# A change to a kernel

A Trainium2 kernel in raw Bass. Each change is traced through the code before it is run; then its result is given, and at the end why.

## The inputs

From the reference program:

~~~python
kernel_name = 'mk_adaln_ffn_d1_seqx_r4_ea4fd5'
_drawn_inputs = setup_inputs
def setup_inputs(seed: int=0):
    np.random.seed(seed)
    _w = jnp.asarray
    def _rec_inputs():
        import jax
        import jax.numpy as jnp
        _rk = jax.random.key(seed)
        x = -0.000125 + 0.9999 * jax.random.normal(jax.random.fold_in(_rk, 1), (32, 64, 1024), jnp.float32)
        _lenS = 64 - jax.random.randint(jax.random.fold_in(_rk, 7), (32,), 0, max(1, 64 // 4) + 1, jnp.int32)
        _lenS2 = 64 - jax.random.randint(jax.random.fold_in(_rk, 8), (32,), 0, max(1, 64 // 4) + 1, jnp.int32)
        itok_B_0_7 = jax.random.randint(jax.random.fold_in(_rk, 11), (32,), 0, 8, jnp.int32)
        return (x, itok_B_0_7)
    x, itok_B_0_7 = _rec_inputs()
    def _L0_cond_setup():
        import jax, jax.numpy as jnp
        import numpy as np
        TOP_K = 2
        LANG_BIAS = 5.0
        SCALING = 32.0 / 16.0
        LANGUAGE_PAD_ID = -1
        key = jax.random.key(seed)
        ks = jax.random.split(key, 6)
        B, T, D, O, E, R = (4, 512, 1024, 1024, 8, 16)
        x = jax.random.normal(ks[0], (B, T, D), dtype=jnp.float32)
        language_ids = jax.random.randint(ks[1], (B,), 0, E).astype(jnp.int64)
        W = jax.random.normal(ks[2], (O, D), dtype=jnp.float32) * (1.0 / np.sqrt(D))
        Wr = jax.random.normal(ks[3], (E, D), dtype=jnp.float32) * (1.0 / np.sqrt(D))
        A = jax.random.normal(ks[4], (E, R, D), dtype=jnp.float32) * (1.0 / np.sqrt(D))
        Bm = jax.random.normal(ks[5], (O, R), dtype=jnp.float32) * 0.0
        Bm = jnp.broadcast_to(Bm, (E, O, R)) + jax.random.normal(ks[5], (E, O, R), dtype=jnp.float32) * 0.02
        return {'x': x, 'language_ids': language_ids, 'W': W, 'Wr': Wr, 'A': A, 'B': Bm}
    _L0_cond_all = _L0_cond_setup()
    _L0_cond_in = {k: v for k, v in _L0_cond_all.items() if k in ('W', 'Wr', 'A', 'B')}
    del _L0_cond_all
    def _L0_ffn_setup():
        import jax, jax.numpy as jnp
        import numpy as np
        OUT, IN, RANK = (1024, 1024, 256)
        B, T = (4, 1024)
        key = jax.random.key(seed)
        kx, ku, ks, kv = jax.random.split(key, 4)
        x = jax.random.normal(kx, (B, T, IN), dtype=jnp.float32)
        U = jax.random.normal(ku, (OUT, RANK), dtype=jnp.float32) / np.sqrt(OUT)
        S = jax.random.uniform(ks, (RANK,), dtype=jnp.float32, minval=0.1, maxval=10.0)
        S = jnp.sort(S)[::-1]
        V = jax.random.normal(kv, (IN, RANK), dtype=jnp.float32) / np.sqrt(IN)
        return {'x': x, 'U': U, 'S': S, 'V': V}
    _L0_ffn_all = _L0_ffn_setup()
    _L0_ffn_in = {k: v for k, v in _L0_ffn_all.items() if k in ('U', 'S', 'V')}
    del _L0_ffn_all
    return {'x': x, 'itok_B_0_7': itok_B_0_7, 'L0_cond_W': _L0_cond_in['W'], 'L0_cond_Wr': _L0_cond_in['Wr'], 'L0_cond_A': _L0_cond_in['A'], 'L0_cond_B': _L0_cond_in['B'], 'L0_ffn_U': _L0_ffn_in['U'], 'L0_ffn_S': _L0_ffn_in['S'], 'L0_ffn_V': _L0_ffn_in['V']}
def setup_inputs(seed=0):
    import zlib
    import numpy as np
    out = dict(_drawn_inputs(seed))
    spreads = {}
    factors = {'L0_cond_Wr': 4.052}
    for name, (base, spread) in spreads.items():
        noise = np.random.default_rng([zlib.crc32(name.encode()), seed]).standard_normal(out[name].shape)
        drawn = base * np.exp(spread * noise) if base else spread * noise
        out[name] = jnp.asarray(drawn.astype(out[name].dtype))
    for name, factor in factors.items():
        out[name] = (out[name] * factor).astype(out[name].dtype)
    return out
~~~

## The kernel

This version passes the check below. Parts that the changes do not touch are left out, as marked.

~~~python
from contextlib import ExitStack
import concourse.bass as bass
from concourse import mybir
F32 = mybir.dt.float32
F32R = mybir.dt.float32r
I32 = mybir.dt.int32
U32 = mybir.dt.uint32
ALU = mybir.AluOpType
ACT = mybir.ActivationFunctionType
LANG_BIAS = 5.0
SCALING = 32.0 / 16.0
def adaln_ffn(nc, xt, x, ids, VW, W, AW, B, U, S, out):
    P = 128
    TILES, _, DC, _ = xt.shape
    D = DC * P
    E = 8
    ER = AW.shape[2] - E
    R = ER // E
    OC, _, HQ = W.shape
    O = OC * P
    RANK = U.shape[1] * P
    MC = RANK // P
    BANK = 512
    HALF = D // BANK
    CPB = BANK // P
    LOG = ER
    Z0 = ER + E
    COLS = ER + E + RANK
    MH = HQ // P
    WRING = 4
    XTR = 4
    XR = 6
    GATE_STEPS = 7
    FINS = 4
    assert ER == P and O == D and DC == 2 * MH and RANK * 2 == BANK and COLS <= BANK
    x_v = x.rearrange("(g p) d -> g p d", p=P)
    out_v = out.rearrange("b t d -> (b t) d").rearrange("(g p) d -> g p d", p=P)
    with ExitStack() as ctx:
        def sb(name, shape, dt):
            return ctx.enter_context(nc.sbuf_tensor(name, shape, dt))
        def bank(name):
            return ctx.enter_context(nc.psum_tensor(name, [P, BANK], F32))
        def sem(name):
            return ctx.enter_context(nc.semaphore(name))
        x_all = sb("x_all", [P, XR, D], F32)
        xt_raw = sb("xt_raw", [P, XTR, DC, P], F32)
        xT_hi = sb("xT_hi", [P, 2, DC, P], F32R)
        xT_lo = sb("xT_lo", [P, 2, DC, P], F32R)
        vw_raw = sb("vw_raw", [P, OC, RANK + HQ], F32)
        w_raw = sb("w_raw", [P, OC, HQ], F32)
        w_hi = sb("w_hi", [P, WRING, HQ], F32R)
        w_lo = sb("w_lo", [P, WRING, HQ], F32R)
        v_hi = sb("v_hi", [P, OC, RANK], F32R)
        v_lo = sb("v_lo", [P, OC, RANK], F32R)
        aw_raw = sb("aw_raw", [P, DC, ER + E], F32)
        b_raw = sb("b_raw", [P, OC, ER], F32)
        b_hi = sb("b_hi", [P, OC, ER], F32R)
        b_lo = sb("b_lo", [P, OC, ER], F32R)
        proj_hi = sb("proj_hi", [P, DC, COLS], F32R)
        proj_lo = sb("proj_lo", [P, DC, COLS], F32R)
        u_raw = sb("u_raw", [P, MC, O], F32)
        us_hi = sb("us_hi", [P, MC, O], F32R)
        us_lo = sb("us_lo", [P, MC, O], F32R)
        s_col = sb("s_col", [P, MC], F32)
        bv_hi = sb("bv_hi", [P, RANK], F32R)
        bv_lo = sb("bv_lo", [P, RANK], F32R)
        ident = sb("ident", [P, P], F32)
        zeros = sb("zeros", [P, P], F32R)
        ids_i = sb("ids_i", [P, TILES], I32)
        ids_f = sb("ids_f", [P, TILES], F32)
        iota_e = sb("iota_e", [P, E], F32)
        target = sb("target", [P, TILES, E], F32)
        logit = sb("logit", [P, E], F32)
        top = sb("top", [P, 8], F32)
        top_i = sb("top_i", [P, 8], U32)
        dtop = sb("dtop", [P, 2], F32)
        etop = sb("etop", [P, 2], F32)
        esum = sb("esum", [P, 1], F32)
        rsum = sb("rsum", [P, 1], F32)
        chosen = sb("chosen", [P, 2, E], F32)
        pick = sb("pick", [P, 2, E], F32)
        gate = sb("gate", [P, E], F32)
        gh = sb("gh", [P, ER], F32)
# ... lines 84 to 91 stand in the diff
        zt = bank("zt")
        bv_ps = zt[:, RANK:2 * RANK]
        vw_load = [sem(f"vw_load{k}") for k in range(OC)]
        vw_rest_load = sem("vw_rest_load")
        w_load = [sem(f"w_load{k}") for k in range(OC)]
        aw_load = sem("aw_load")
        b_load = sem("b_load")
        u_load = sem("u_load")
        s_load = sem("s_load")
        ids_load = sem("ids_load")
        xt_load = [sem(f"xt_load{j}") for j in range(XTR)]
        x_load = [sem(f"x_load{j}") for j in range(XR)]
        stored = [sem(f"stored{j}") for j in range(XR)]
# ... lines 105 to 119 left out
        us_lo_done = sem("us_lo_done")
# ... lines 121 to 124 left out
        xt_lo = sem("xt_lo")
        pj_done = sem("pj_done")
        gate_step = sem("gate_step")
        dtop_ready = sem("dtop_ready")
        exp_done = sem("exp_done")
        gh_done = sem("gh_done")
        gt_done = sem("gt_done")
        gt_hi = sem("gt_hi")
        gt_lo = sem("gt_lo")
# ... lines 134 to 147 stand in the diff
        @block.sync
        def _(sp):
            def load_w(k):
                sp.dma_start(w_raw[:, k, :], W[k, :, :]).then_inc(w_load[k], 16)
            def load_xt(t):
                if t >= XTR:
                    sp.wait_ge(xt_lo, t - XTR + 1)
                sp.dma_start(xt_raw[:, t % XTR, :, :], xt[t, :, :, :]).then_inc(xt_load[t % XTR], 16)
            def load_x(t):
# ... lines 157 to 165 stand in the diff
                sp.dma_start(vw_raw[:, k, :], VW[k, :, :]).then_inc(vw_load[k], 16)
            sp.dma_start(ids_i[:, :], ids).then_inc(ids_load, 16)
            load_w(0)
            load_w(1)
            sp.dma_start(aw_raw[:, :, :], AW).then_inc(aw_load, 16)
            load_xt(0)
            load_w(2)
            load_w(3)
            sp.dma_start(b_raw[:, :, :], B).then_inc(b_load, 16)
            for k in range(4, OC):
                load_w(k)
            load_xt(1)
            sp.dma_start(s_col[:, :], S).then_inc(s_load, 16)
            sp.dma_start(u_raw[:, :, :], U).then_inc(u_load, 16)
            for t in range(2, XTR):
                load_xt(t)
            for t in range(XR):
                load_x(t)
# ... lines 184 to 201 stand in the diff
        @block.gpsimd
        def _(pool):
            nc.gpsimd.memset(zeros[:, :].bitcast(F32), 0.0).then_inc(const, 1)
            nc.gpsimd.memset(ident[:, :], 0.0).then_inc(const, 1)
            pool.wait_ge(const, 2)
            nc.gpsimd.affine_select(out=ident[:, :], in_=ident[:, :], compare_op=ALU.not_equal, fill=1.0,
# ... lines 208 to 217 stand in the diff
                nc.tensor.matmul(dst, l_hi, r_hi, start=first, stop=False, skip_group_check=shared)
                nc.tensor.matmul(dst, l_hi, r_lo, start=False, stop=False, skip_group_check=shared)
                return nc.tensor.matmul(dst, l_lo, r_hi, start=False, stop=last, skip_group_check=shared)
            def p_dst(h, m):
                j = MH * h + m
                return fin[j // 2][:, RANK * (j % 2):RANK * (j % 2 + 1)]
            def p_first():
                last = None
                pe.wait_ge(v_hi_done, 1)
                for m in range(MH):
                    if m < 2:
                        pe.wait_ge(w_hi_done, m + 1)
                    cols = slice(m * P, (m + 1) * P)
                    nc.tensor.matmul(p_dst(0, m), w_hi[:, 0, cols], v_hi[:, 0, :], start=False, stop=False,
                                     skip_group_check=True)
                pe.wait_ge(v_lo_done, 1)
                for m in range(MH):
                    cols = slice(m * P, (m + 1) * P)
                    nc.tensor.matmul(p_dst(0, m), w_hi[:, 0, cols], v_lo[:, 0, :], start=False, stop=False,
                                     skip_group_check=True)
                pe.wait_ge(w_lo_done, 1)
                for m in range(MH):
                    cols = slice(m * P, (m + 1) * P)
                    last = nc.tensor.matmul(p_dst(0, m), w_lo[:, 0, cols], v_hi[:, 0, :], start=False, stop=True,
                                            skip_group_check=True)
                last.then_inc(w_used, 1)
            def p_chunk(i):
                h, k = divmod(i, OC)
                pe.wait_ge(w_lo_done, i + 1)
                if h == 0:
                    pe.wait_ge(v_lo_done, k + 1)
                for m in range(MH):
                    cols = slice(m * P, (m + 1) * P)
                    last = triple(p_dst(h, m), w_hi[:, i % WRING, cols], w_lo[:, i % WRING, cols],
                                  v_hi[:, k, :], v_lo[:, k, :], False, True, shared=True)
# ... lines 253 to 307 stand in the diff
                        pe.wait_ge(aw_lo, 1)
                        pe.wait_ge(p_lo, 2)
                    if s == 0 and k in (MH, MH + 2):
                        pe.wait_ge(p_lo, k // 2 + 1)
# ... lines 312 to 335 stand in the diff
                nc.tensor.matmul(fin[n % FINS][:, :].rearrange("p (c n) -> p c n", c=CPB), zeros[:, :],
                                 zero_row, start=True, stop=True)
            p_first()
            for i in range(1, 2 * OC):
                p_chunk(i)
# ... lines 341 to 361 stand in the diff
                h, k = divmod(i, OC)
                if i == 0:
                    nc.scalar.copy(w_hi[:, 0, 0:P], w_chunk(0)[:, 0:P]).then_inc(w_hi_done, 1)
                    act.wait_ge(vw_rest_load, 16)
                    nc.scalar.copy(w_hi[:, 0, P:HQ], w_chunk(0)[:, P:HQ]).then_inc(w_hi_done, 1)
                    return
                if i >= OC:
                    act.wait_ge(w_load[i - OC], 16)
                if i >= WRING:
                    act.wait_ge(w_used, i - WRING + 1)
                nc.scalar.copy(w_hi[:, i % WRING, :], w_chunk(i)).then_inc(w_hi_done, 1)
            def split_v(k):
                act.wait_ge(vw_load[k], 16)
                nc.scalar.copy(v_hi[:, k, :], vw_raw[:, k, 0:RANK]).then_inc(v_hi_done, 1)
            def split_p(b):
                act.wait_ge(w_used, OC if b < 2 else 2 * OC)
                nc.scalar.copy(proj_hi[:, 2 * b:2 * b + 2, Z0:COLS],
                               fin[b][:, :].rearrange("p (c n) -> p c n", c=2)).then_inc(p_hi, 1)
            def split_x(t):
                act.wait_ge(xt_load[t % XTR], 16 * (t // XTR + 1))
                if t >= 2:
                    act.wait_ge(pj_done, t - 1)
                nc.scalar.copy(xT_hi[:, t % 2, :, :], xt_raw[:, t % XTR, :, :]).then_inc(xt_hi, 1)
# ... lines 385 to 403 stand in the diff
            act.wait_ge(const, 3 + E)
            nc.scalar.activation(esum[:, :], iota_e[:, 0:1], ACT.Exp).then_inc(act_warm, 1)
            act.wait_ge(act_warm, 1)
            for i in range(2 * OC):
                if i < OC:
                    split_v(i)
                split_w(i)
                if i == OC + 1:
                    act.wait_ge(aw_load, 16)
                    nc.scalar.copy(proj_hi[:, :, 0:Z0], aw_raw[:, :, :]).then_inc(aw_hi, 1)
                if i == OC + 3:
                    split_p(0)
                    split_p(1)
                if i == OC + 4:
                    split_x(0)
                if i == OC + 6:
                    act.wait_ge(b_load, 16)
                    nc.scalar.copy(b_hi[:, :, :], b_raw[:, :, :]).then_inc(b_hi_done, 1)
# ... lines 422 to 436 stand in the diff
                dve.wait_ge(w_hi_done, i + 2)
                nc.vector.tensor_sub(w_lo[:, i % WRING, :], w_chunk(i),
                                     w_hi[:, i % WRING, :].bitcast(F32)).then_inc(w_lo_done, 1)
            def split_v(k):
                dve.wait_ge(v_hi_done, k + 1)
                nc.vector.tensor_sub(v_lo[:, k, :], vw_raw[:, k, 0:RANK], v_hi[:, k, :].bitcast(F32)).then_inc(v_lo_done, 1)
            def split_p(b):
                dve.wait_ge(p_hi, b + 1)
                nc.vector.tensor_sub(proj_lo[:, 2 * b:2 * b + 2, Z0:COLS],
                                     fin[b][:, :].rearrange("p (c n) -> p c n", c=2),
                                     proj_hi[:, 2 * b:2 * b + 2, Z0:COLS].bitcast(F32)).then_inc(p_lo, 1)
            def scale_u(m):
                dve.wait_ge(us_hi_done, m + 1)
                nc.vector.scalar_tensor_tensor(us_lo[:, m, :], u_raw[:, m, :], s_col[:, m:m + 1],
                                               us_hi[:, m, :].bitcast(F32), ALU.mult, ALU.subtract).then_inc(us_lo_done, 1)
            def make_target():
                dve.wait_ge(ids_load, 16)
                dve.wait_ge(const, 3 + E)
                nc.vector.tensor_copy(ids_f[:, :], ids_i[:, :]).then_inc(setup, 1)
                dve.wait_ge(setup, 1)
                nc.vector.tensor_tensor(
                    target[:, :, :],
                    ids_f[:, :].rearrange("p (t o) -> p t o", o=1).to_broadcast([P, TILES, E]),
# ... lines 460 to 469 stand in the diff
                nc.vector.drain()
                nc.vector.tensor_scalar(dtop[:, :], top[:, 0:2], top[:, 0:1], None, ALU.subtract).then_inc(dtop_ready, 1)
                nc.vector.max_index(top_i[:, :], top[:, :], logit[:, :]).then_inc(gate_step, 1)
                dve.wait_ge(gate_step, n + 3)
                nc.vector.tensor_tensor(chosen[:, :, :],
                                        iota_e[:, :].rearrange("p (o e) -> p o e", o=1).to_broadcast([P, 2, E]),
# ... lines 476 to 482 stand in the diff
                dve.wait_ge(gate_step, n + 4)
                nc.vector.tensor_tensor(pick[:, :, :], chosen[:, :, :],
                                        etop[:, :].rearrange("p (j o) -> p j o", o=1).to_broadcast([P, 2, E]),
                                        ALU.mult).then_inc(gate_step, 1)
                dve.wait_ge(gate_step, n + 6)
# ... lines 488 to 528 stand in the diff
                split_w(i)
                if i == OC:
                    make_target()
                if i == OC + 1:
                    dve.wait_ge(aw_hi, 1)
                    nc.vector.tensor_sub(proj_lo[:, :, 0:Z0], aw_raw[:, :, :],
                                         proj_hi[:, :, 0:Z0].bitcast(F32)).then_inc(aw_lo, 1)
                if i == OC + 3:
                    split_p(0)
                    split_p(1)
            split_p(2)
            split_p(3)
# ... lines 541 to 547 stand in the diff
            dve.wait_ge(bv_hi_done, 1)
            nc.vector.scalar_tensor_tensor(bv_lo[:, :], bv_ps, SCALING, bv_hi[:, :].bitcast(F32),
                                           ALU.mult, ALU.subtract).then_inc(bv_lo_done, 1)
            split_gh(0)
# ... lines 552 to 569 stand in the diff
    from concourse.bass_utils import run_bass_kernel_spmd
    P = 128
    x = np.ascontiguousarray(inputs["x"])
    NB, SEQ, D = x.shape
    TILES, DC = NB * SEQ // P, D // P
    A, Wr, B, U, S, V = (np.asarray(inputs[n]) for n in
                         ("L0_cond_A", "L0_cond_Wr", "L0_cond_B", "L0_ffn_U", "L0_ffn_S", "L0_ffn_V"))
    E, R, _ = A.shape
    O, RANK = V.shape
    OC = O // P
    W = np.asarray(inputs["L0_cond_W"]).reshape(P, OC, D)
    x2 = x.reshape(NB * SEQ, D)
    laid = {
        "xt": x2.reshape(TILES, P, DC, P).transpose(0, 3, 2, 1),
        "x": x2,
        "ids": np.repeat(np.asarray(inputs["itok_B_0_7"]), SEQ).reshape(TILES, P).T,
        "VW": np.concatenate([V.reshape(P, OC, RANK), W[:, :, :D // 2]], axis=2).transpose(1, 0, 2),
        "W": W[:, :, D // 2:].transpose(1, 0, 2),
        "AW": np.concatenate([A.reshape(E * R, D).T, Wr.T], axis=1).reshape(DC, P, E * R + E).transpose(1, 0, 2),
        "B": B.reshape(E, P, O // P, R).transpose(1, 2, 0, 3).reshape(P, O // P, E * R),
        "U": U.reshape(O, RANK // P, P).transpose(2, 1, 0),
        "S": S.reshape(RANK // P, P).T,
# ... lines 592 to 602 left out
~~~

## The check

Each version is built for the chip and then run in the instruction-level simulator with its race detector on. The run must end, and the outputs must be finite and agree with the reference within bounds. A version can fail by a data race, a semaphore race, a deadlock, NaN or inf, wrong values, a read of memory that it has not written, or a refusal by the build. The simulator fills memory that was never written with NaN and refuses most reads of bytes that still belong to an earlier tile.

## Change 1, to the kernel above

~~~diff
--- before.py
+++ after.py
@@ -84,8 +84,15 @@
         ghT_hi = sb("ghT_hi", [P, P], F32R)
         ghT_lo = sb("ghT_lo", [P, P], F32R)
         z_sb = sb("z_sb", [P, RANK], F32)
-        zT_hi = sb("zT_hi", [P, 2, RANK], F32R)
-        zT_lo = sb("zT_lo", [P, 2, RANK], F32R)
+        zs = sb("zs", [P, 5, P], F32)
+        zh = w_hi[:, :, :].rearrange("p c n -> p (c n)")[:, 0:2 * 7 * P].rearrange("p (q j n) -> p q j n", q=2, j=7)
+        zl = w_lo[:, :, :].rearrange("p c n -> p (c n)")[:, 0:2 * 7 * P].rearrange("p (q j n) -> p q j n", q=2, j=7)
+        y = vw_raw[:, :, :].rearrange("p c n -> p (c n)")[:, 0:MC * O].rearrange("p (m o) -> p m o", m=MC)
+        tsum = vw_raw[:, :, :].rearrange("p c n -> p (c n)")[:, MC * O:2 * MC * O].rearrange("p (j n) -> p j n", n=BANK)
+        ups = vw_raw[:, :, :].rearrange("p c n -> p (c n)")[:, 2 * MC * O:2 * MC * O + 3 * BANK].rearrange(
+            "p (j n) -> p j n", n=BANK)
+        th = v_hi[:, :, :].rearrange("p c n -> p (c n)").rearrange("p (j n) -> p j n", n=BANK)
+        tl = v_lo[:, :, :].rearrange("p c n -> p (c n)").rearrange("p (j n) -> p j n", n=BANK)
         pj = [bank("pj0"), bank("pj1")]
         fin = [bank(f"fin{n}") for n in range(FINS)]
         gt = bank("gt")
@@ -134,14 +141,31 @@
         z_done = sem("z_done")
         z_copied = sem("z_copied")
         zt_done = sem("zt_done")
-        zt_hi = sem("zt_hi")
-        zt_lo = sem("zt_lo")
-        fin_done = sem("fin_done")
-        fin_free = sem("fin_free")
+        x22_copied = sem("x22_copied")
+        sums_done = sem("sums_done")
+        za_hi = sem("za_hi")
+        za_lo = sem("za_lo")
+        zb_hi = sem("zb_hi")
+        zb_lo = sem("zb_lo")
+        y_done = sem("y_done")
+        tsum_done = sem("tsum_done")
+        th_done = sem("th_done")
+        tl_done = sem("tl_done")
+        prod = sem("prod")
+        u_copied = sem("u_copied")
+        fin_read = sem("fin_read")
+        side_add = sem("side_add")
+        end_prod = sem("end_prod")
+        end_read = sem("end_read")
         LAST = TILES - 1
-        PIECES = HALF * TILES + 1
-        def fin_bank(i):
-            return fin[i % FINS]
+        PAIRS = TILES // 2
+        SP_PAIRS = PAIRS - 1
+        PRODS = 7
+        READS = 6
+        ADDS = 3
+        bank_a, bank_b, bank_c, bank_d = fin
+        def pj_bank(t):
+            return bank_c if t == 2 else pj[t % 2]
         def w_chunk(i):
             return vw_raw[:, i, RANK:RANK + HQ] if i < OC else w_raw[:, i - OC, :]
         block = ctx.enter_context(nc.Block())
@@ -157,9 +181,11 @@
                 if t >= XR:
                     sp.wait_ge(stored[t % XR], 16 * (t // XR))
                 sp.dma_start(x_all[:, t % XR, :], x_v[t, :, :]).then_inc(x_load[t % XR], 16)
-            def store(t):
-                sp.wait_ge(fin_free, HALF * t + HALF)
-                sp.dma_start(out_v[t, :, :], x_all[:, t % XR, :]).then_inc(stored[t % XR], 16)
+            def store_pair(p):
+                sp.wait_ge(fin_read, READS * p + 6)
+                sp.dma_start(out_v[2 * p, :, :], x_all[:, (2 * p) % XR, :]).then_inc(stored[(2 * p) % XR], 16)
+                sp.wait_ge(side_add, ADDS * p + 3)
+                sp.dma_start(out_v[2 * p + 1, :, :], x_all[:, (2 * p + 1) % XR, :]).then_inc(stored[(2 * p + 1) % XR], 16)
             first = RANK + P
             sp.dma_start(vw_raw[:, 0, 0:first], VW[0, :, 0:first]).then_inc(vw_load[0], 16)
             for k in (1, *range(3, OC)):
@@ -184,18 +210,17 @@
             for s in range(TILES):
                 if s + XTR < TILES:
                     load_xt(s + XTR)
-                if s >= 3 and s - 3 + XR < TILES:
-                    load_x(s - 3 + XR)
-                if s >= 2:
-                    store(s - 2)
-            for n in range(HALF):
-                cols = slice(n * BANK, (n + 1) * BANK)
-                sp.wait_ge(fin_free, HALF * (LAST - 1) + n + 1)
-                sp.dma_start(out_v[LAST - 1, :, cols], x_all[:, (LAST - 1) % XR, cols]).then_inc(stored[(LAST - 1) % XR], 16)
-            for n in range(3):
-                lo, hi = ((0, BANK), (BANK, BANK + BANK // 2), (BANK + BANK // 2, D))[n]
-                sp.wait_ge(fin_free, HALF * LAST + n + 1)
-                sp.dma_start(out_v[LAST, :, lo:hi], x_all[:, LAST % XR, lo:hi]).then_inc(stored[LAST % XR], 16)
+                if s >= 6 and s % 2 == 0:
+                    load_x(s)
+                    load_x(s + 1)
+                if s >= 5 and s % 2 == 1:
+                    store_pair((s - 5) // 2)
+            store_pair(SP_PAIRS - 1)
+            for n in range(5):
+                t, lo, hi = ((LAST - 1, 0, BANK), (LAST - 1, BANK, D), (LAST, 0, BANK),
+                             (LAST, BANK, BANK + BANK // 2), (LAST, BANK + BANK // 2, D))[n]
+                sp.wait_ge(end_read, n + 1)
+                sp.dma_start(out_v[t, :, lo:hi], x_all[:, t % XR, lo:hi]).then_inc(stored[t % XR], 16)
             for j in range(XR):
                 n = len(range(j, TILES, XR)) + (2 if j == LAST % XR else 1 if j == (LAST - 1) % XR else 0)
                 sp.wait_ge(stored[j], 16 * n)
@@ -208,10 +233,37 @@
                                     base=0, pattern=[[-1, P]], channel_multiplier=1).then_inc(const, 1)
             for e in range(E):
                 nc.gpsimd.memset(iota_e[:, e:e + 1], float(e)).then_inc(const, 1)
-            for t in range(TILES):
+            def split_x(t):
                 pool.wait_ge(xt_hi, t + 1)
                 nc.gpsimd.tensor_sub(xT_lo[:, t % 2, :, :], xt_raw[:, t % XTR, :, :],
                                      xT_hi[:, t % 2, :, :].bitcast(F32)).then_inc(xt_lo, 1)
+            def make_tsum():
+                pool.wait_ge(y_done, 2)
+                nc.gpsimd.tensor_sub(tsum[:, 0, :], y[:, 0, BANK:], y[:, 0, 0:BANK]).then_inc(tsum_done, 1)
+                nc.gpsimd.tensor_sub(tsum[:, 2, :], y[:, 1, BANK:], y[:, 0, BANK:]).then_inc(tsum_done, 1)
+                pool.wait_ge(tsum_done, 1)
+                nc.gpsimd.tensor_sub(tsum[:, 1, :], y[:, 1, BANK:], tsum[:, 0, :]).then_inc(tsum_done, 1)
+                pool.wait_ge(tsum_done, 3)
+                nc.gpsimd.tensor_sub(tsum[:, 3, :], y[:, 1, 0:BANK], tsum[:, 1, :]).then_inc(tsum_done, 1)
+            def side(t, n, j):
+                cols = slice(n * BANK, (n + 1) * BANK)
+                pool.wait_ge(x_load[t % XR], 16 * (t // XR + 1))
+                nc.gpsimd.tensor_add(x_all[:, t % XR, cols], x_all[:, t % XR, cols], ups[:, j, :]).then_inc(side_add, 1)
+            for t in range(3):
+                split_x(t)
+            make_tsum()
+            split_x(3)
+            split_x(4)
+            for p in range(SP_PAIRS):
+                pool.wait_ge(fin_read, READS * p + 1)
+                side(2 * p + 1, 0, 1)
+                side(2 * p, 1, 1)
+                if 2 * p + 5 < TILES:
+                    split_x(2 * p + 5)
+                pool.wait_ge(fin_read, READS * p + 3)
+                side(2 * p + 1, 1, 2)
+                if 2 * p + 6 < TILES:
+                    split_x(2 * p + 6)
         @block.tensor
         def _(pe):
             def triple(dst, l_hi, l_lo, r_hi, r_lo, first, last, shared=False):
@@ -253,55 +305,88 @@
                 last.then_inc(w_used, 1)
             def project(t, k):
                 q = t % 2
-                return triple(pj[q][:, 0:COLS], xT_hi[:, q, k, :], xT_lo[:, q, k, :],
+                return triple(pj_bank(t)[:, 0:COLS], xT_hi[:, q, k, :], xT_lo[:, q, k, :],
                               proj_hi[:, k, :], proj_lo[:, k, :], k == 0, k == DC - 1)
             def transpose_gh(t):
                 pe.wait_ge(gh_done, t + 1)
                 nc.tensor.transpose(gt[:, 0:P], gh[:, :], ident[:, :]).then_inc(gt_done, 1)
             def mix(t):
                 pe.wait_ge(gt_lo, t + 1)
-                triple(pj[t % 2][:, Z0:COLS], ghT_hi[:, :], ghT_lo[:, :], bv_hi[:, :], bv_lo[:, :],
+                triple(pj_bank(t)[:, Z0:COLS], ghT_hi[:, :], ghT_lo[:, :], bv_hi[:, :], bv_lo[:, :],
                        False, True, shared=True).then_inc(z_done, 1)
             def transpose_z(t):
                 pe.wait_ge(z_copied, t + 1)
-                if t >= 1:
-                    pe.wait_ge(zt_lo, t)
+                if t >= 2 and t % 2 == 0:
+                    pe.wait_ge(za_lo, t // 2)
+                    pe.wait_ge(sums_done, 4 * (t // 2))
+                if t >= 2 and t % 2 == 1:
+                    pe.wait_ge(sums_done, 4 * (t // 2))
+                c = RANK * (t % 2)
                 for m in range(MC):
-                    last = nc.tensor.transpose(zt[:, m * P:(m + 1) * P], z_sb[:, m * P:(m + 1) * P], ident[:, :])
+                    last = nc.tensor.transpose(zt[:, c + m * P:c + (m + 1) * P], z_sb[:, m * P:(m + 1) * P], ident[:, :])
                 last.then_inc(zt_done, 1)
-            def expand(t, n, parts=range(MC)):
-                i = HALF * t + n
-                q = t % 2
-                o = slice(n * BANK, (n + 1) * BANK)
-                if 0 in parts:
-                    pe.wait_ge(zt_lo, t + 1)
-                    if i >= FINS:
-                        pe.wait_ge(fin_free, i - FINS + 1)
-                for m in parts:
-                    zk = slice(m * P, (m + 1) * P)
-                    last = triple(fin_bank(i)[:, :], zT_hi[:, q, zk], zT_lo[:, q, zk], us_hi[:, m, o], us_lo[:, m, o],
-                                  m == 0, m == MC - 1)
-                    if m == MC - 1:
-                        last.then_inc(fin_done, 1)
-            def expand_end(j):
-                i = HALF * LAST + 1 + j
-                q = LAST % 2
-                o = slice(BANK + j * (BANK // 2), BANK + (j + 1) * (BANK // 2))
-                pe.wait_ge(fin_free, i - FINS + 1)
+            def product(p, dst, x, y_hi, y_lo, first, last):
+                q = p % 2
+                triple(dst[:, :], zh[:, q, x, :], zl[:, q, x, :], y_hi, y_lo, first, last, shared=True).then_inc(prod, 1)
+            def us(m, n):
+                cols = slice(n * BANK, (n + 1) * BANK)
+                return us_hi[:, m, cols], us_lo[:, m, cols]
+            def t_of(j):
+                return th[:, j, :], tl[:, j, :]
+            def p1(p):
+                pe.wait_ge(za_lo, p + 1)
+                if p >= 1:
+                    pe.wait_ge(fin_read, READS * (p - 1) + 4)
+                product(p, bank_a, 0, *us(0, 0), True, False)
+            def p6(p):
+                pe.wait_ge(zb_lo, p + 1)
+                if p >= 1:
+                    pe.wait_ge(fin_read, READS * (p - 1) + 1)
+                product(p, bank_b, 4, *t_of(1), True, True)
+            def p7(p):
+                if p >= 1:
+                    pe.wait_ge(fin_read, READS * (p - 1) + 5)
+                product(p, bank_c, 5, *t_of(2), True, False)
+            def p5(p):
+                if p >= 1:
+                    pe.wait_ge(fin_read, READS * (p - 1) + 6)
+                product(p, bank_d, 3, *t_of(0), True, False)
+            def p2(p):
+                pe.wait_ge(u_copied, p + 1)
+                product(p, bank_a, 1, *us(1, 0), False, True)
+            def p4(p):
+                pe.wait_ge(fin_read, READS * p + 2)
+                product(p, bank_c, 2, *t_of(3), False, True)
+            def p3(p):
+                pe.wait_ge(fin_read, READS * p + 3)
+                product(p, bank_d, 6, *us(1, 1), False, True)
+            def first_part(p):
+                if p == 0:
+                    pe.wait_ge(us_lo_done, MC)
+                    pe.wait_ge(tl_done, 2)
+                p1(p)
+                p6(p)
+                p7(p)
+                p5(p)
+                p2(p)
+            def second_part(p):
+                p4(p)
+                p3(p)
+            def expand_end(dst, x, lo, hi):
+                q = (PAIRS - 1) % 2
                 for m in range(MC):
-                    zk = slice(m * P, (m + 1) * P)
-                    last = triple(fin_bank(i)[:, 0:BANK // 2], zT_hi[:, q, zk], zT_lo[:, q, zk],
-                                  us_hi[:, m, o], us_lo[:, m, o], m == 0, m == MC - 1)
-                last.then_inc(fin_done, 1)
+                    last = triple(dst[:, 0:hi - lo], zh[:, q, x + m, :], zl[:, q, x + m, :],
+                                  us_hi[:, m, lo:hi], us_lo[:, m, lo:hi], m == 0, m == MC - 1)
+                last.then_inc(end_prod, 1)
             def make_bv():
                 pe.wait_ge(b_lo_done, 1)
                 for c in range(OC):
                     last = triple(bv_ps, b_hi[:, c, :], b_lo[:, c, :], v_hi[:, c, :], v_lo[:, c, :],
                                   c == 0, c == OC - 1)
                 last.then_inc(bv_done, 1)
-            def step(s, gh_at=1, mix_at=4, z_after=None):
+            def step(s, gh_at=1, mix_at=4):
                 pe.wait_ge(xt_lo, s + 1)
-                if s >= 2:
+                if s >= 3:
                     pe.wait_ge(z_copied, s - 1)
                 for k in range(DC):
                     if s == 0 and k == 0:
@@ -312,24 +397,19 @@
                     last = project(s, k)
                     if s >= 1 and k == gh_at:
                         transpose_gh(s - 1)
-                    if s >= 1 and k == mix_at and k < DC - 1:
+                    if s >= 1 and k == mix_at:
                         if s == 1:
                             pe.wait_ge(bv_lo_done, 1)
                         mix(s - 1)
                 last.then_inc(pj_done, 1)
                 if s == 0:
                     make_bv()
-                if s >= 1 and mix_at == DC - 1:
-                    mix(s - 1)
-                if s >= 1 and z_after is None:
+                if s >= 1:
                     transpose_z(s - 1)
-                if s == 2:
-                    pe.wait_ge(us_lo_done, MC)
-                if s >= 2 and s < LAST:
-                    for n in range(HALF):
-                        expand(s - 2, n)
-                        if z_after == n:
-                            transpose_z(s - 1)
+                if s >= 3 and s % 2 == 1 and s < LAST:
+                    first_part((s - 3) // 2)
+                if s >= 4 and s % 2 == 0:
+                    second_part((s - 4) // 2)
             pe.wait_ge(const, 1)
             zero_row = zeros[:, :].rearrange("p (o n) -> p o n", o=1).to_broadcast([P, CPB, P])
             for n in range(6):
@@ -341,21 +421,33 @@
             pe.wait_ge(const, 3)
             step(0)
             step(1)
-            step(2, gh_at=5, mix_at=DC - 1, z_after=0)
-            for s in range(3, TILES):
+            step(2, gh_at=4, mix_at=6)
+            step(3, gh_at=4, mix_at=6)
+            for s in range(4, TILES):
                 step(s)
-            expand(LAST - 2, 0)
-            expand(LAST - 2, 1, parts=[0])
+            p = SP_PAIRS - 1
+            p1(p)
+            p6(p)
+            p7(p)
+            p5(p)
             transpose_gh(LAST)
-            expand(LAST - 2, 1, parts=[1])
-            expand(LAST - 1, 0, parts=[0])
+            p2(p)
+            p4(p)
             mix(LAST)
-            expand(LAST - 1, 0, parts=[1])
+            p3(p)
             transpose_z(LAST)
-            expand(LAST - 1, 1)
-            expand(LAST, 0)
-            for j in range(2):
-                expand_end(j)
+            pe.wait_ge(za_lo, PAIRS)
+            pe.wait_ge(fin_read, READS * p + 1)
+            expand_end(bank_b, 0, 0, BANK)
+            pe.wait_ge(fin_read, READS * p + 4)
+            expand_end(bank_a, 0, BANK, D)
+            pe.wait_ge(zb_lo, PAIRS)
+            pe.wait_ge(fin_read, READS * p + 5)
+            expand_end(bank_c, 2, 0, BANK)
+            pe.wait_ge(fin_read, READS * p + 6)
+            expand_end(bank_d, 2, BANK, BANK + BANK // 2)
+            pe.wait_ge(end_read, 1)
+            expand_end(bank_b, 2, BANK + BANK // 2, D)
         @block.scalar
         def _(act):
             def split_w(i):
@@ -385,19 +477,56 @@
             def scale_u(m):
                 nc.scalar.activation(us_hi[:, m, :], u_raw[:, m, :], ACT.Copy,
                                      scale=s_col[:, m:m + 1]).then_inc(us_hi_done, 1)
+            def make_y(m):
+                nc.scalar.activation(y[:, m, :], u_raw[:, m, :], ACT.Copy, scale=s_col[:, m:m + 1]).then_inc(y_done, 1)
+            def split_t(b):
+                act.wait_ge(tsum_done, 2 * b + 2 if b == 1 else 3)
+                nc.scalar.copy(th[:, 2 * b:2 * b + 2, :], tsum[:, 2 * b:2 * b + 2, :]).then_inc(th_done, 1)
+            def split_za(t):
+                p = t // 2
+                act.wait_ge(zt_done, t + 1)
+                if p >= 2:
+                    act.wait_ge(prod, PRODS * (p - 1))
+                nc.scalar.copy(zh[:, p % 2, 0:MC, :], zt[:, 0:RANK].rearrange("p (m n) -> p m n", m=MC)).then_inc(za_hi, 1)
+            def split_zb(t):
+                p = t // 2
+                act.wait_ge(zt_done, t + 1)
+                if p >= 1:
+                    act.wait_ge(zb_lo, p)
+                nc.scalar.copy(zs[:, 0, :], zt[:, RANK + P:2 * RANK]).then_inc(x22_copied, 1)
+                act.wait_ge(sums_done, 4 * p + 4)
+                nc.scalar.copy(zh[:, p % 2, 2:7, :], zs[:, :, :]).then_inc(zb_hi, 1)
+            def copy_u(p):
+                act.wait_ge(prod, PRODS * p + 1)
+                if p >= 1:
+                    act.wait_ge(fin_read, READS * (p - 1) + 1)
+                nc.scalar.copy(ups[:, 0, :], bank_a[:, :]).then_inc(u_copied, 1)
+            def hand_on(t):
+                act.wait_ge(gt_done, t + 1)
+                nc.scalar.copy(ghT_hi[:, :], gt[:, 0:P]).then_inc(gt_hi, 1)
+                act.wait_ge(z_done, t + 1)
+                nc.scalar.copy(z_sb[:, :], pj_bank(t)[:, Z0:COLS]).then_inc(z_copied, 1)
+            def exp_top(s):
+                act.wait_ge(dtop_ready, s + 1)
+                nc.scalar.activation(etop[:, :], dtop[:, :], ACT.Exp, accum_out=esum[:, :]).then_inc(exp_done, 1)
             def step(s):
-                if s >= 1 and s + 1 < TILES:
+                if s + 1 < TILES:
                     split_x(s + 1)
-                if s >= 1:
-                    act.wait_ge(gt_done, s)
-                    nc.scalar.copy(ghT_hi[:, :], gt[:, 0:P]).then_inc(gt_hi, 1)
-                    act.wait_ge(z_done, s)
-                    nc.scalar.copy(z_sb[:, :], pj[(s - 1) % 2][:, Z0:COLS]).then_inc(z_copied, 1)
-                    act.wait_ge(zt_done, s)
-                    nc.scalar.copy(zT_hi[:, (s - 1) % 2, :], zt[:, 0:RANK]).then_inc(zt_hi, 1)
-                if s < TILES:
-                    act.wait_ge(dtop_ready, s + 1)
-                    nc.scalar.activation(etop[:, :], dtop[:, :], ACT.Exp, accum_out=esum[:, :]).then_inc(exp_done, 1)
+                hand_on(s - 1)
+                if s % 2 == 1:
+                    split_za(s - 1)
+                    exp_top(s)
+                    if s == 1:
+                        for m in range(MC):
+                            make_y(m)
+                    if s >= 3:
+                        copy_u((s - 3) // 2)
+                else:
+                    if s == 2:
+                        for b in range(2):
+                            split_t(b)
+                    exp_top(s)
+                    split_zb(s - 1)
             first = RANK + P
             act.dma_start(vw_raw[:, 0, first:], VW[0, :, first:]).then_inc(vw_rest_load, 16)
             act.dma_start(vw_raw[:, 2, :], VW[2, :, :]).then_inc(vw_load[2], 16)
@@ -422,15 +551,19 @@
             split_p(2)
             split_p(3)
             split_x(1)
-            step(0)
+            exp_top(0)
             act.wait_ge(s_load, 16)
             act.wait_ge(u_load, 16)
             scale_u(0)
             act.wait_ge(bv_done, 1)
             nc.scalar.activation(bv_hi[:, :], bv_ps, ACT.Copy, scale=SCALING).then_inc(bv_hi_done, 1)
             scale_u(1)
-            for s in range(1, TILES + 1):
+            for s in range(1, TILES):
                 step(s)
+            hand_on(LAST)
+            act.wait_ge(zt_done, LAST + 1)
+            nc.scalar.copy(zh[:, (PAIRS - 1) % 2, MC:2 * MC, :],
+                           zt[:, RANK:2 * RANK].rearrange("p (m n) -> p m n", m=MC)).then_inc(zb_hi, 1)
         @block.vector
         def _(dve):
             def split_w(i):
@@ -460,10 +593,9 @@
                     iota_e[:, :].rearrange("p (o e) -> p o e", o=1).to_broadcast([P, TILES, E]),
                     ALU.is_equal).then_inc(setup, 1)
             def gates_top(s):
-                q = s % 2
                 n = GATE_STEPS * s
                 dve.wait_ge(pj_done, s + 1)
-                nc.vector.scalar_tensor_tensor(logit[:, :], target[:, s, :], LANG_BIAS, pj[q][:, LOG:LOG + E],
+                nc.vector.scalar_tensor_tensor(logit[:, :], target[:, s, :], LANG_BIAS, pj_bank(s)[:, LOG:LOG + E],
                                                ALU.mult, ALU.add).then_inc(gate_step, 1)
                 nc.vector.drain()
                 nc.vector.max(top[:, :], logit[:, :]).then_inc(gate_step, 1)
@@ -476,7 +608,6 @@
                                         top_i[:, 0:2].rearrange("p (j o) -> p j o", o=1).to_broadcast([P, 2, E]),
                                         ALU.is_equal).then_inc(gate_step, 1)
             def gates_apply(s):
-                q = s % 2
                 n = GATE_STEPS * s
                 dve.wait_ge(exp_done, s + 1)
                 nc.vector.reciprocal(rsum[:, :], esum[:, :]).then_inc(gate_step, 1)
@@ -488,41 +619,86 @@
                 nc.vector.tensor_add(gate[:, :], pick[:, 0, :], pick[:, 1, :]).then_inc(gate_step, 1)
                 dve.wait_ge(gate_step, n + 7)
                 nc.vector.scalar_tensor_tensor(gh[:, :].rearrange("p (e r) -> p e r", e=E),
-                                               pj[q][:, 0:ER].rearrange("p (e r) -> p e r", e=E), rsum[:, :],
+                                               pj_bank(s)[:, 0:ER].rearrange("p (e r) -> p e r", e=E), rsum[:, :],
                                                gate[:, :].rearrange("p (e o) -> p e o", o=1).to_broadcast([P, E, R]),
                                                ALU.mult, ALU.mult).then_inc(gh_done, 1)
             def split_gh(t):
                 dve.wait_ge(gt_hi, t + 1)
                 nc.vector.tensor_sub(ghT_lo[:, :], gt[:, 0:P], ghT_hi[:, :].bitcast(F32)).then_inc(gt_lo, 1)
-            def split_z(t):
-                q = t % 2
-                dve.wait_ge(zt_hi, t + 1)
-                nc.vector.tensor_sub(zT_lo[:, q, :], zt[:, 0:RANK], zT_hi[:, q, :].bitcast(F32)).then_inc(zt_lo, 1)
-            def residual(t, n):
-                i = HALF * t + n
+            def split_t(b):
+                dve.wait_ge(th_done, b + 1)
+                nc.vector.tensor_sub(tl[:, 2 * b:2 * b + 2, :], tsum[:, 2 * b:2 * b + 2, :],
+                                     th[:, 2 * b:2 * b + 2, :].bitcast(F32)).then_inc(tl_done, 1)
+            def split_za(t):
+                p = t // 2
+                dve.wait_ge(za_hi, p + 1)
+                nc.vector.tensor_sub(zl[:, p % 2, 0:MC, :], zt[:, 0:RANK].rearrange("p (m n) -> p m n", m=MC),
+                                     zh[:, p % 2, 0:MC, :].bitcast(F32)).then_inc(za_lo, 1)
+            def sums(p):
+                n = 4 * p
+                dve.wait_ge(x22_copied, p + 1)
+                nc.vector.tensor_add(zs[:, 1, :], zt[:, RANK:RANK + P], zs[:, 0, :]).then_inc(sums_done, 1)
+                dve.wait_ge(sums_done, n + 1)
+                nc.vector.tensor_sub(zs[:, 2, :], zs[:, 1, :], zt[:, 0:P]).then_inc(sums_done, 1)
+                dve.wait_ge(sums_done, n + 2)
+                nc.vector.tensor_sub(zs[:, 3, :], zs[:, 0, :], zs[:, 2, :]).then_inc(sums_done, 1)
+                nc.vector.tensor_sub(zs[:, 4, :], zt[:, P:RANK], zs[:, 2, :]).then_inc(sums_done, 1)
+            def split_zb(p):
+                dve.wait_ge(zb_hi, p + 1)
+                nc.vector.tensor_sub(zl[:, p % 2, 2:7, :], zs[:, :, :],
+                                     zh[:, p % 2, 2:7, :].bitcast(F32)).then_inc(zb_lo, 1)
+            def up(p, j):
+                if j == 1:
+                    dve.wait_ge(u_copied, p + 1)
+                dve.wait_ge(prod, PRODS * p + j + 1)
+                if p >= 1:
+                    dve.wait_ge(side_add, ADDS * (p - 1) + 1 + j)
+                if j == 2:
+                    dve.wait_ge(fin_read, READS * p + 1)
+                nc.vector.tensor_add(ups[:, j, :], (bank_b if j == 1 else bank_c)[:, :], ups[:, j - 1, :]).then_inc(fin_read, 1)
+            def residual(p, src, after, t, n):
                 cols = slice(n * BANK, (n + 1) * BANK)
-                if n == 0:
-                    dve.wait_ge(x_load[t % XR], 16 * (t // XR + 1))
-                dve.wait_ge(fin_done, i + 1)
-                nc.vector.tensor_add(x_all[:, t % XR, cols], fin_bank(i)[:, :],
-                                     x_all[:, t % XR, cols]).then_inc(fin_free, 1)
-            def residual_end(j):
-                i = HALF * LAST + 1 + j
-                cols = slice(BANK + j * (BANK // 2), BANK + (j + 1) * (BANK // 2))
-                dve.wait_ge(fin_done, i + 1)
-                nc.vector.tensor_add(x_all[:, LAST % XR, cols], fin_bank(i)[:, 0:BANK // 2],
-                                     x_all[:, LAST % XR, cols]).then_inc(fin_free, 1)
+                dve.wait_ge(x_load[t % XR], 16 * (t // XR + 1))
+                dve.wait_ge(prod, PRODS * p + after)
+                nc.vector.tensor_add(x_all[:, t % XR, cols], src[:, :], x_all[:, t % XR, cols]).then_inc(fin_read, 1)
+            def xb1(p):
+                residual(p, bank_d, 4, 2 * p + 1, 1)
+            def xa0(p):
+                residual(p, bank_a, 5, 2 * p, 0)
+            def xb0(p):
+                dve.wait_ge(side_add, ADDS * p + 1)
+                residual(p, bank_c, 6, 2 * p + 1, 0)
+            def xa1(p):
+                dve.wait_ge(side_add, ADDS * p + 2)
+                residual(p, bank_d, 7, 2 * p, 1)
+            def residual_end(n, src, t, lo, hi):
+                dve.wait_ge(x_load[t % XR], 16 * (t // XR + 1))
+                dve.wait_ge(end_prod, n + 1)
+                nc.vector.tensor_add(x_all[:, t % XR, lo:hi], src[:, 0:hi - lo], x_all[:, t % XR, lo:hi]).then_inc(end_read, 1)
             def step(s):
-                if s >= 1:
-                    split_gh(s - 1)
+                split_gh(s - 1)
+                if s == 3:
+                    for b in range(2):
+                        split_t(b)
+                if s >= 3 and s % 2 == 1:
+                    split_zb((s - 3) // 2)
                 gates_top(s)
                 gates_apply(s)
-                if s >= 2 and s < LAST:
-                    residual(s - 2, 0)
-                if s >= 1:
-                    split_z(s - 1)
-                if s >= 2 and s < LAST:
-                    residual(s - 2, 1)
+                if s % 2 == 1:
+                    if s >= 3 and s < LAST:
+                        p = (s - 3) // 2
+                        up(p, 1)
+                        up(p, 2)
+                        xb1(p)
+                        xa0(p)
+                    if s < LAST:
+                        split_za(s - 1)
+                else:
+                    sums((s - 2) // 2)
+                    if s >= 4:
+                        p = (s - 4) // 2
+                        xb0(p)
+                        xa1(p)
             for i in range(2 * OC):
                 if i < OC:
                     split_v(i)
@@ -541,7 +717,8 @@
             dve.wait_ge(b_hi_done, 1)
             nc.vector.tensor_sub(b_lo[:, :, :], b_raw[:, :, :], b_hi[:, :, :].bitcast(F32)).then_inc(b_lo_done, 1)
             dve.wait_ge(setup, 2)
-            step(0)
+            gates_top(0)
+            gates_apply(0)
             dve.wait_ge(s_load, 16)
             dve.wait_ge(u_load, 16)
             scale_u(0)
@@ -552,18 +729,26 @@
             scale_u(1)
             gates_top(1)
             gates_apply(1)
-            split_z(0)
+            split_za(0)
             for s in range(2, TILES):
                 step(s)
+            p = SP_PAIRS - 1
+            up(p, 1)
+            up(p, 2)
             split_gh(LAST)
-            residual(LAST - 2, 0)
-            residual(LAST - 2, 1)
-            split_z(LAST)
-            residual(LAST - 1, 0)
-            residual(LAST - 1, 1)
-            residual(LAST, 0)
-            for j in range(2):
-                residual_end(j)
+            split_za(LAST - 1)
+            xb1(p)
+            xa0(p)
+            xb0(p)
+            dve.wait_ge(zb_hi, PAIRS)
+            nc.vector.tensor_sub(zl[:, (PAIRS - 1) % 2, MC:2 * MC, :], zt[:, RANK:2 * RANK].rearrange("p (m n) -> p m n", m=MC),
+                                 zh[:, (PAIRS - 1) % 2, MC:2 * MC, :].bitcast(F32)).then_inc(zb_lo, 1)
+            xa1(p)
+            residual_end(0, bank_b, LAST - 1, 0, BANK)
+            residual_end(1, bank_a, LAST - 1, BANK, D)
+            residual_end(2, bank_c, LAST, 0, BANK)
+            residual_end(3, bank_d, LAST, BANK, BANK + BANK // 2)
+            residual_end(4, bank_b, LAST, BANK + BANK // 2, D)
 def kernel(**inputs):
     import numpy as np
     import concourse.bacc as bacc
~~~

### Trace

1. The diff, in order.
 - Buffers: zT_hi/zT_lo are dropped and zs is added. zh/zl alias w_hi/w_lo, y/tsum/ups alias vw_raw, and th/tl alias v_hi/v_lo.
 - Semaphores: fin_done/fin_free/zt_hi/zt_lo are replaced by za_*, zb_*, prod, fin_read, side_add, end_*. `pj_bank(2)` becomes fin[2].
 - SP: pairwise stores, a new load_x schedule, five end stores.
 - Pool: make_tsum and side adds.
 - PE: zt halves by parity, seven products per pair, new tail.
 - ACT: make_y, split_t, split_za, split_zb, copy_u.
 - DVE: sums, splits, up, residuals, new tail.

2. Sizes. TILES=16, LAST=15, PAIRS=8, SP_PAIRS=7, MC=2. w_hi has 4·512=2048 elements per partition and zh needs 1792. vw_raw has 8·768=6144, with y 0–2047, tsum 2048–4095, ups 4096–5631. v_hi has 2048, exactly 4·512. SBUF shrinks: zs is 2560 bytes, the two zT tensors were 4096.

3. Arithmetic. Let x11,x12 be the even tile's halves, x21,x22 the odd's. zs gives x22, S1=x21+x22, S2=S1−x11, S3=x22−S2=x11−x21, S4=x12−S2, landing at zh 2..6. tsum gives T1=Y12−Y11, T2=Y22−T1, T3=Y22−Y12, and index 3 = Y21−T2.
 ups0=P1, ups1=P1+S2·T2, ups2=ups1+S3·T3. xa0 gets P1+P2. xa1 gets S1·T1+S4·Y22 plus ups1. xb0 gets S3·T3+x22(Y21−T2) plus ups1. xb1 gets S1·T1 plus ups2. These are Winograd's four blocks with the right signs and halves. hi/lo splits keep precision.

4. Does an alias overwrite live data? zh is first written by split_za(0), after ACT passed `act.wait_ge(w_used, ... 2 * OC)` in split_p(2). Each w_used follows PE waits on w_lo_done and v_lo_done, so DVE's reads are covered too. The same chain covers make_y on vw_raw. Pool's tsum waits y_done 2. th overwrites v_hi at ACT step 2, after ACT's bv_done wait, so make_bv has read it; DVE's tl follows th_done. Closed.

5. tsum order. Pool waits 1 before index 1 and 3 before index 3, and one engine makes the increments in order. split_t waits 3 for indices 0–1 and 4 for 2–3. All Pool operands are SBUF, as the Trainium skill's PSUM page requires.

6. zt bank, now shared by both halves and bv_ps. transpose_z(1) overwrites bv_ps, but mix(0) in step 1 waited bv_lo_done.
 Could transpose_z(t), t odd, hit DVE's split_za(t−1) still reading the bank? It follows mix(t), which waits gt_lo t+1. That comes from split_gh(t) in DVE step t+1, after split_za(t−1). For t=15 the DVE order is split_gh(15), then split_za(14), so that argument fails. However p3(6) precedes transpose_z(15) on PE and waits fin_read 39, xb1(6), which follows split_za(14) on DVE. Ordered.
 Even t waits za_lo t/2 and sums_done 4·(t/2), so t=2 waits 1 and 4, t=14 waits 7 and 28. sums reads zt only after x22_copied, so ACT and DVE do not overlap there. Each DVE instruction has at most one PSUM tensor input.

7. Tile 2 in bank_c. split_p(2) had finished: step 0 waits p_lo 3. Step 2 skips the z_copied wait, but pj is not reused until step 3 (pj[1], z_copied 2) and step 4 (pj[0], z_copied 3). p7(0) overwrites bank_c in step 3 after transpose_z(2) waited z_copied 3. DVE's reads precede gh_done. Closed.

8. Product banks. prod runs p1=1,p6=2,p7=3,p5=4,p2=5,p4=6,p3=7. fin_read runs up1=1,up2=2,xb1=3,xa0=4,xb0=5,xa1=6. Reuse in pair p: bank_a waits xa0, bank_b up1, bank_c xb0, bank_d xa1 of p−1. Within the pair p2 waits u_copied (ACT has read bank_a), p4 waits up2, p3 waits xb1. Start is True on the first product only, so bank_c and bank_d accumulate onto set bits.

9. ups and zs reuse. copy_u waits up1 of p−1. up(p,1) waits side_add 3(p−1)+2, both of Pool's ups1 readers; up(p,2) waits 3(p−1)+3. zs0 is rewritten after zb_lo p; DVE's dependent sums wait sums_done n+1 and n+2. zh slot p%2 waits prod 7(p−1), so pair p−2 is complete; p=7 waits 42.

10. x_all. side 1 and 2 touch (odd,0) and (even,1), which xb0 and xa1 await through side_add 3p+1 and 3p+2. side 3 touches (odd,1) after fin_read 3, xb1. Stores wait fin_read 6p+6 and side_add 3p+3. load_x(6) at s=6 needs stored[0], issued at s=5; load_x(14) needs stored[2]≥32, tile 8 from store_pair(4) at s=13.

11. Deadlock, first trips. Pool's make_tsum waits ACT step 1, which needs only earlier splits. split_x(3) and (4) then come before any side wait. split_x(5) waits fin_read 1, from DVE step 3, and is needed at PE step 5. ACT step 2 does exp_top before split_zb, DVE does gates before sums, so neither waits on the other's later work. ACT step 3 reaches copy_u after split_za, while PE p1(0) needs za_lo 1 from earlier. PE p6(0) needs zb_lo 1, made at DVE step 3's start. Middle, s=7: p1(2) needs fin_read 10 from DVE step 5, p5(2) needs 12 from step 6, whose p4 and p3 ran in PE step 6. No cycle.

12. Tail. PE p1..p5 of pair 6 need fin_read up to 36 (DVE step 14) and zb_lo 7 (step 15). p2 needs u_copied 7 from ACT step 15, and that step requires only prod 43. p4 needs 38, before DVE's split_gh(15). mix needs gt_lo 16. p3 needs 39; transpose_z(15) then frees ACT's final copy, and DVE waits zb_hi 8 after xb0, whose p4 is earlier. zb_hi is 7+1, zb_lo 7+1, za_lo 8. End products reuse b,a,c,d after 37,40,41,42 and b again after end_read 1. Stored counts: tile 14 two pieces, tile 15 three, matching the +1 and +2.

13. Build legality. The new views are contiguous merges and splits; 512-column moving operands fit a bank; F32R operands are written as F32R by ACT or DVE. The left-out lines 105 to 119 and 121 to 124 hold other semaphore names, and no use of a removed name is visible.

14. No fault was found. The riskiest access is transpose_z(15) against DVE's late split_za(14), closed by p3's `pe.wait_ge(fin_read, READS * p + 3)`. The forecast is a pass, with residual risk in an unseen builder rule.

Verdict before the run: it passes the check (chance of passing: 88 in 100).

### Result

The version passed the check.

## Why change 1 passed

A near version was refused by the build:

~~~text
AssertionError: ran out of SBUF while allocating tensor zh (dt.float32r[128, 2, 7, 128]); need 7168B, have 6176B (base=223168, top=229344)
  line 784, in kernel: adaln_ffn(nc, *args, out.ap())
  line 88, in adaln_ffn: zh = sb("zh", [P, 2, 7, P], F32R)
  line 40, in sb: return ctx.enter_context(nc.sbuf_tensor(name, shape, dt))
~~~

From that version to this one:

~~~diff
--- before.py
+++ after.py
@@ -86,12 +86,12 @@
         z_sb = sb("z_sb", [P, RANK], F32)
         zs = sb("zs", [P, 5, P], F32)
-        zh = sb("zh", [P, 2, 7, P], F32R)
-        zl = sb("zl", [P, 2, 7, P], F32R)
+        zh = w_hi[:, :, :].rearrange("p c n -> p (c n)")[:, 0:2 * 7 * P].rearrange("p (q j n) -> p q j n", q=2, j=7)
+        zl = w_lo[:, :, :].rearrange("p c n -> p (c n)")[:, 0:2 * 7 * P].rearrange("p (q j n) -> p q j n", q=2, j=7)
         y = vw_raw[:, :, :].rearrange("p c n -> p (c n)")[:, 0:MC * O].rearrange("p (m o) -> p m o", m=MC)
         tsum = vw_raw[:, :, :].rearrange("p c n -> p (c n)")[:, MC * O:2 * MC * O].rearrange("p (j n) -> p j n", n=BANK)
         ups = vw_raw[:, :, :].rearrange("p c n -> p (c n)")[:, 2 * MC * O:2 * MC * O + 3 * BANK].rearrange(
             "p (j n) -> p j n", n=BANK)
-        th = w_raw[:, 0:4, :].bitcast(F32R)
-        tl = w_raw[:, 4:8, :].bitcast(F32R)
+        th = v_hi[:, :, :].rearrange("p c n -> p (c n)").rearrange("p (j n) -> p j n", n=BANK)
+        tl = v_lo[:, :, :].rearrange("p c n -> p (c n)").rearrange("p (j n) -> p j n", n=BANK)
         pj = [bank("pj0"), bank("pj1")]
         fin = [bank(f"fin{n}") for n in range(FINS)]
@@ -718,5 +718,6 @@
             nc.vector.tensor_sub(b_lo[:, :, :], b_raw[:, :, :], b_hi[:, :, :].bitcast(F32)).then_inc(b_lo_done, 1)
             dve.wait_ge(setup, 2)
-            step(0)
+            gates_top(0)
+            gates_apply(0)
             dve.wait_ge(s_load, 16)
             dve.wait_ge(u_load, 16)
~~~

The version holds because its new operands are views of finished buffers. Beyond the dropped zT pair it allocates only `zs`, 2560 bytes per partition.

The near version declared `zh = sb("zh", [P, 2, 7, P], F32R)`. The message gives 7168 bytes needed against 229344 − 223168 = 6176 left. `zl` would need 7168 more. The deciding rule, SBUF capacity per partition, comes from the message. Here `zh` and `zl` take 1792 of the 2048 elements of `w_hi` and `w_lo`, so they cost nothing.

Reuse creates the other risk, overwriting live weights. ACT reaches `split_za(0)` only after `split_p(2)` has passed `act.wait_ge(w_used, OC if b < 2 else 2 * OC)`, that is 16. Every weight matmul has then finished, with the DVE splits feeding it. `v_hi` lives longer, because `make_bv` reads it. ACT waits on `bv_done` before `split_t` writes `th`, and DVE writes `tl` only after `th_done`.

The near version also called `step(0)` on DVE, which begins with `split_gh(-1)`, whose `gt_hi` wait is for 0. The build stopped earlier, so that fault was not run. The passing version calls `gates_top(0)` and `gates_apply(0)` instead.

On a chip. No chip run of this version is shown, and a pass in the simulator leaves that open.

The trace in hindsight. The forecast was right. Steps 2 and 4 decided it: the sizes fit and the aliased buffers are dead before reuse. Recounts of 3 and 5 to 11 agree with the code, except that "needs only earlier splits" in step 11 holds for Pool's share alone. ACT step 1 also waits on PE and DVE, through `pj_done`, `gt_done`, `z_done`, `zt_done` and `dtop_ready`, and none of those waits needs `make_tsum`.

Step 12 is false in "requires only prod 43". `copy_u(6)` also waits `fin_read` 6·5+1 = 31, and its ACT step first waits inside `hand_on(14)`, `split_za(14)` and `exp_top(15)`. None of these needs PE's `p2(6)`, so no cycle appears.

Step 13 is too wide in "written as F32R by ACT or DVE". Pool writes `xT_lo`; the words hold for the new operands. Its remark on removed names rested partly on left-out lines, and the successful build settles that doubt and the builder doubt of step 14.

To carry over. When large scratch tensors become views of earlier weight buffers to fit SBUF, add up the bytes that remain, then find for each view the wait showing that the last reader of the old contents has finished before the first new write.
